# A change to a kernel

A Trainium2 kernel in raw Bass. Each change is traced through the code before it is run; then its result is given, and at the end why.

## The inputs

From the reference program:

~~~python
kernel_name = 'mk_gps_d1_gnn_r8_305a37'
~~~

The reference program's inputs, by name, type and shape:

~~~text
x: float32 [12500, 256]
src: int32 [200000]
dst: int32 [200000]
L0_gnn_weight: float32 [256, 256]
L0_gnn_attn_l: float32 [4, 64]
L0_gnn_attn_r: float32 [4, 64]
L0_mix_Wq: float32 [256, 256]
L0_mix_Wk: float32 [256, 256]
L0_mix_Wv: float32 [256, 256]
L0_mix_Wm: float32 [256, 256]
L0_mix_W1: float32 [512, 512]
L0_mix_W2: float32 [512, 256]
L0_mix_g1: float32 [256]
L0_mix_b1: float32 [256]
L0_mix_g2: float32 [256]
L0_mix_b2: float32 [256]
L0_ffn_sW1: float32 [256, 256]
L0_ffn_sb1: float32 [256]
L0_ffn_sW2: float32 [256, 128]
L0_ffn_sb2: float32 [128]
L0_ffn_sW3: float32 [128, 256]
L0_ffn_sb3: float32 [256]
L0_ffn_eW1: float32 [4, 256, 128]
L0_ffn_eb1: float32 [4, 128]
L0_ffn_eW2: float32 [4, 128, 64]
L0_ffn_eb2: float32 [4, 64]
L0_ffn_eW3: float32 [4, 64, 256]
L0_ffn_eb3: float32 [4, 256]
L0_ffn_gW: float32 [256, 4]
L0_ffn_gb: float32 [4]
~~~

## The kernel

This version passes the check below. Parts that the changes do not touch are left out, as marked.

~~~python
from contextlib import ExitStack
import concourse.bass as bass
from concourse import mybir
F32 = mybir.dt.float32
F32R = mybir.dt.float32r
I32 = mybir.dt.int32
ALU = mybir.AluOpType
ACT = mybir.ActivationFunctionType
AXX = mybir.AxisListType.X
N_NODES = 12500
C = 256
HEADS, HEAD_CH = 4, 64
MIX_HEADS, MIX_CH = 8, 32
EXPERTS, TOPK = 4, 2
LN_EPS, ATT_EPS = 1e-5, 1e-6
P = 128
R = 125
T = 4
GR = R * T
NG = N_NODES // GR
CK = C // P
BANK = 512
XT_W = C + HEADS
XA_W = XT_W + HEADS
KX_W = C + 2
W_AT, W_TOTAL = {}, 0
for _name, _chunks, _cols in (("Wq", 2, 256), ("W1", 4, 512), ("W2", 4, 256), ("sW1", 2, 256), ("sW2", 2, 128),
                              ("sW3", 1, 256), ("eW1", 8, 128), ("eW2", 4, 128), ("eW3", 2, 256)):
    W_AT[_name] = (W_TOTAL, _cols)
    W_TOTAL += _chunks * _cols
SEMAPHORES = (
    "base", "den", "den_rows", "dx", "e1_lo", "e1_mm", "e1_relu", "e2_hi", "e2_lo", "e2_mm", "e2_relu", "e2g",
    "g_hi", "g_split", "gate_rows", "gates", "gath", "gb", "gnn", "gw", "h_lo", "h_mm", "h_relu", "hb_mm", "ident", "lg", "lg_mm", "lt_mm",
    "idx0", "idx1", "k_exp", "k_hi", "k_mm", "k_split", "kf", "kvT", "kv_mm", "kx", "kxT", "kxs", "kxt_mm", "mT",
    "mT_hi", "m_mm", "m_norm", "masks", "mt", "mv_m", "mv_x", "mv_x1", "mv_y", "mv_z", "out", "out_mm", "p1_act",
    "p1_dve", "p1_pe", "p1_pool", "q", "q_den", "q_exp", "q_min", "q_mm", "qz", "qz_hi", "rs_m", "rs_x", "rs_x1", "rs_y",
    "rs_z", "s1_lo", "s1_mm", "s1_relu", "s2_lo", "s2_mm", "s2_relu", "scaleT", "scale_t", "soft_exp", "soft_sub",
    "st0", "st1", "t", "tab0", "tab1", "tables", "top_exp", "w2", "w2_mean", "w_first", "w_hi", "w_later", "w_lo",
    "w_split1", "x0", "x1", "x1T", "x1T_hi", "x1t", "xT", "xT_hi", "x_norm", "x_split", "xmid", "xn1", "xr_hi",
    "xr_ones", "xt2", "xt_mm", "xts", "y", "y0", "y1", "zT", "z_hi", "z_norm", "zeroed", "zt",
)
FIRST_LOADS, LATER_LOADS = 4, 29
def gps_layer(nc, A):
    ctx = ExitStack()
    with ctx:
        def sb(name, shape, dt=F32, stack=ctx):
            return stack.enter_context(nc.sbuf_tensor(name, shape, dt))
        S = {name: ctx.enter_context(nc.semaphore("s_" + name)) for name in SEMAPHORES}
        def due(count):
            return not isinstance(count, int) or count > 0
        table_xt = nc.dram_tensor("table_xt", [N_NODES, XT_W], F32)
        table_al = nc.dram_tensor("table_al", [N_NODES, HEADS], F32)
        xt_rows = table_xt.ap().rearrange("(g p j) n -> g p j n", p=R, j=T)
        al_rows = table_al.ap().rearrange("(g p j) n -> g p j n", p=R, j=T)
        x_rows = A["x"].rearrange("(g p j) n -> g p j n", p=R, j=T)
        out_rows = A["out"].rearrange("(g p j) n -> g p j n", p=R, j=T)
        src_rows = A["src"][0:N_NODES].rearrange("(g p j) -> g p j", p=R, j=T)
        dst_rows = A["dst"][0:N_NODES].rearrange("(g p j) -> g p j", p=R, j=T)
        ident = sb("ident", [P, P])
        w_hi = sb("w_hi", [P, W_TOTAL], F32R)
        w_lo = sb("w_lo", [P, W_TOTAL], F32R)
        out_bias = sb("out_bias", [P, C], F32R)
        gate_sel = sb("gate_sel", [P, 2, P], F32R)
        gate_w = sb("gate_w", [P, CK, 2, P], F32R)
        ksum_h = sb("ksum_h", [P, CK, MIX_HEADS])
        den_sel = sb("den_sel", [P, CK, P], F32R)
        g_hi = sb("g_hi", [P, CK, C], F32R)
        g_lo = sb("g_lo", [P, CK, C], F32R)
        g2_bc = sb("g2_bc", [R, C])
        b2_bc = sb("b2_bc", [R, C])
        h_bias = sb("h_bias", [P, 4])
        s1_bias = sb("s1_bias", [P, 2])
# ... lines 73 to 87 left out
        LX, LM, LY, LZ = (0, 4), 1, 2, 3
# ... lines 89 to 97 left out
        qf = sb("qf", [P, CK, GR])
        idx = [sb(f"idx{n}", [R, 2, T], I32) for n in range(2)]
        ctx1 = ExitStack()
        w_raw = sb("w_raw", [P, W_TOTAL], stack=ctx1)
# ... lines 102 to 135 left out
        h_hi = sb("h_hi", [P, 4, GR], F32R)
        h_lo = sb("h_lo", [P, 4, GR], F32R)
        z_hi = sb("z_hi", [P, CK, GR], F32R)
        z_lo = sb("z_lo", [P, CK, GR], F32R)
# ... lines 140 to 156 left out
        top_hi = sb("top_hi", [R, T, EXPERTS], F32R)
        gnn = sb("gnn", [R, T, HEAD_CH])
        psum = ctx.enter_context(nc.psum_tensor("psum", [P, 8, BANK], F32))
        def colT(b, n=None):
            return psum[:, b, 0:GR] if n is None else psum[:, b:b + n, 0:GR]
        def rowt(b, j):
            return psum[0:R, b + j // 2, (j % 2) * C:(j % 2 + 1) * C]
        def rows4(b):
            return psum[0:R, b:b + 2, :].rearrange("p b (j n) -> p (b j) n", j=2)
        def wslice(t, name, chunk, lo=0, n=None):
            at, cols = W_AT[name]
            at += chunk * cols + lo
            return t[:, at:at + (cols if n is None else n)]
        def split_mm(pe, out, w, x, first, last):
            (wh, wl), (xh, xl) = w, x
            pe.matmul(out, wh, xh, start=first, stop=False)
            pe.matmul(out, wh, xl, start=False, stop=False)
            return pe.matmul(out, wl, xh, start=False, stop=last)
        block = ctx.enter_context(nc.Block())
        def steps(eng, step, first, last):
            turns = (last - first) // 2
            with eng.Fori(first, first + 2 * turns, 2) as i:
                step(i, first % 2)
                step(i + 1, (first + 1) % 2)
            for i in range(first + 2 * turns, last):
                step(i, i % 2)
        def dma16(v, par):
            return 16 * (v // 2 + 1) if isinstance(v, int) else 8 * (v - par) + 16
        def load_idx(sp, v, par):
            sp.dma_start(idx[par][:, 0, :], src_rows[v]).then_inc(S[f"idx{par}"], 16)
            sp.dma_start(idx[par][:, 1, :], dst_rows[v]).then_inc(S[f"idx{par}"], 16)
        def wr(name, chunks):
            at, cols = W_AT[name]
            return w_raw[:, at:at + chunks * cols].rearrange("p (c n) -> p c n", c=chunks)
        def rows_of(name):
            return A[name].rearrange("(c p) n -> p c n", p=P)
        def column(name):
            return A[name].rearrange("(c p) -> p c", p=P)
# ... lines 195 to 199 left out
        def enter_phase2(eng):
            eng.wait_ge(S["p1_pe"], 1)
            eng.wait_ge(S["p1_act"], 1)
            eng.wait_ge(S["p1_dve"], 1)
            eng.wait_ge(S["p1_pool"], 1)
            eng.wait_ge(S["tables"], 1)
        @block.sync
        def _(sp):
            def load_x(v, par, prefix):
                sp.dma_start(xb[par][:], x_rows[v]).then_inc(S[f"{prefix}{par}"], 16)
# ... lines 210 to 220 left out
            def load(to, of):
                sp.dma_start(to, of, allow_slow_non_contiguous=True).then_inc(S["w_later"], 16)
# ... lines 223 to 228 left out
            load(wr("eW1", 8), A["L0_ffn_eW1"].rearrange("e (c p) n -> p (e c) n", p=P))
            load(wr("eW3", 2), A["L0_ffn_eW3"].rearrange("e g n -> (e g) n").rearrange("(q p) n -> p q n", p=P))
            load(gw_raw[:], rows_of("L0_ffn_gW"))
            load(wv[:], rows_of("L0_mix_Wv"))
            load(wm[:], rows_of("L0_mix_Wm"))
            load(g1_col[:], column("L0_mix_g1"))
            load(b1_col[:], column("L0_mix_b1"))
            load(s1_bias[:], column("L0_ffn_sb1"))
            load(s2_bias[:], column("L0_ffn_sb2"))
            load(e1_bias[:], A["L0_ffn_eb1"].rearrange("e p -> p e"))
            load(e2_bias[:], A["L0_ffn_eb2"].rearrange("e g -> (e g)").rearrange("(q p) -> p q", p=P))
            load(g2_bc[:], A["L0_mix_g2"].partition_broadcast(R))
            load(b2_bc[:], A["L0_mix_b2"].partition_broadcast(R))
            for e in range(EXPERTS):
                load(ew2_halves[:, e, e % 2, :], A["L0_ffn_eW2"][e])
            for at in (0, 32, 64):
                load(ob_raw[at:at + EXPERTS, :], A["L0_ffn_eb3"])
                load(ob_raw[at + EXPERTS:at + EXPERTS + 1, :], A["L0_ffn_sb3"].rearrange("(o n) -> o n", o=1))
            def phase1(v, par):
                if not isinstance(v, int) or v + 3 < NG:
                    sp.wait_ge(S["xn1"], T * (v + 2))
                    load_x(v + 3, 1 - par, "x")
                elif v + 2 <= NG:
                    sp.wait_ge(S["xn1"], T * (v + 2))
                    load_x((v + 3) % 2, (v + 3) % 2, "y")
                    load_idx(sp, (v + 3) % 2, (v + 3) % 2)
                sp.wait_ge(S["xts"], 2 * (v + 1))
                sp.dma_start(xt_rows[v], xts[par][:, :, 0:XT_W]).then_inc(S[f"tab{par}"], 16)
                sp.dma_start(al_rows[v], xts[par][:, :, XT_W:XA_W]).then_inc(S[f"tab{par}"], 16)
            steps(sp, phase1, 0, NG - 5)
            for v in range(NG - 5, NG):
                phase1(v, v % 2)
            sp.wait_ge(S["tab0"], 32 * ((NG + 1) // 2))
            sp.wait_ge(S["tab1"], 32 * (NG // 2))
            sp.nop().then_inc(S["tables"], 1)
            enter_phase2(sp)
            sp.dma_start(gb_bc[:], A["L0_ffn_gb"].partition_broadcast(R)).then_inc(S["gw"], 16)
            def phase2(i, par, a=True, c=True, more=True):
                if a and more:
                    sp.wait_ge(S["gath"], 128 * (i + 1))
                    load_idx(sp, i + 2, par)
                if c:
                    if due(i - 1):
                        sp.wait_ge(S["out"], i - 1)
                    sp.dma_start(out_rows[i - 2], xmid[par][:]).then_inc(S[f"st{par}"], 16)
                if a and more:
                    sp.wait_ge(S["t"], i + 1)
                    load_x(i + 2, par, "y")
            phase2(0, 0, c=False)
            phase2(1, 1, c=False)
            steps(sp, phase2, 2, NG - 2)
            for i in range(NG - 2, NG + 2):
                phase2(i, i % 2, a=i < NG, more=False)
            sp.wait_ge(S["st0"], 16 * ((NG + 1) // 2))
            sp.wait_ge(S["st1"], 16 * (NG // 2))
        @block.tensor
        def _(pe):
            def transposes(src, b, done, norm=None, before=0):
                for j in range(T):
                    if norm is not None:
                        pe.wait_ge(S[norm], before + j + 1)
                    for c in range(CK):
                        last = pe.transpose(psum[:, b + c, j * R:(j + 1) * R], src[:, j, c * P:(c + 1) * P],
                                            ident[0:R, 0:R])
                last.then_inc(S[done], 1)
            def tile(t, c, j):
                return t[:, c, j * R:(j + 1) * R]
            def p1_transpose(v, par):
                if due(v):
                    pe.wait_ge(S["x1T"], v)
                transposes(xn1[par], 0, "x1t", "xn1", T * v)
            def p1_k(v, par):
                pe.wait_ge(S["x1T"], v + 1)
                if due(v):
                    pe.wait_ge(S["kf"], v)
                for j in range(T):
                    for c in range(CK):
                        last = split_mm(pe, rowt(2, j), (tile(x1T_hi[par], c, j), tile(x1T_lo[par], c, j)),
                                        (wk_hi[:, c, :], wk_lo[:, c, :]), c == 0, c == CK - 1)
                last.then_inc(S["k_mm"], 1)
            def p1_table(v, par, pair):
                if due(2 * v + pair):
                    pe.wait_ge(S["xts"], 2 * v + pair)
                for j in (2 * pair, 2 * pair + 1):
                    for c in range(CK):
                        last = split_mm(pe, psum[0:R, 4 + j % 2, 0:XA_W],
                                        (tile(x1T_hi[par], c, j), tile(x1T_lo[par], c, j)),
                                        (wx_hi[:, c, :], wx_lo[:, c, :]), c == 0, c == CK - 1)
                last.then_inc(S["xt_mm"], 1)
            def p1_kx(v, par, pair, first=False, last=False):
                if pair == 0:
                    pe.wait_ge(S["k_split"], v + 1)
                    pe.wait_ge(S["x_split"], v + 1)
                for j in (2 * pair, 2 * pair + 1):
                    for q in range(CK):
                        end = split_mm(pe, psum[:, 6 + q, 0:KX_W],
                                       (k_hi[par][:, j, q * P:(q + 1) * P], k_lo[par][:, j, q * P:(q + 1) * P]),
                                       (xr_hi[par][:, j, :], xr_lo[par][:, j, :]),
                                       first and j == 0, last and j == T - 1)
                if pair == 1:
                    end.then_inc(S["kx"], 1)
            def phase1(v, par, kx=True, more=True):
                p1_k(v, par)
                if more:
                    p1_transpose(v + 1, 1 - par)
                for pair in range(2):
                    p1_table(v, par, pair)
                    if kx:
                        p1_kx(v - 1, 1 - par, pair, first=isinstance(v, int) and v == 1)
            def hidden(name, chunk, o, b, x, n=CK):
                for c in range(n):
                    last = split_mm(pe, colT(b), (wslice(w_hi, name, chunk + c, o * P, P),
                                                  wslice(w_lo, name, chunk + c, o * P, P)),
                                    (x[0][:, c, :], x[1][:, c, :]), c == 0, c == n - 1)
                return last
            def p2_transpose_x(i):
                transposes(row_n, 2, "xt2", "x_norm", T * i)
            def p2_q(i):
                pe.wait_ge(S["xT"], i + 1)
                for q in range(CK):
                    last = hidden("Wq", 0, q, 6 + q, (xT_hi, xT_lo))
                last.then_inc(S["q_mm"], 1)
            def p2_den(i):
                pe.wait_ge(S["q"], i + 1)
                for j in range(T):
                    for q in range(CK):
                        last = pe.matmul(psum[0:R, 6, j * MIX_HEADS:(j + 1) * MIX_HEADS], tile(qf, q, j),
                                         ksum_h[:, q, :], start=q == 0, stop=q == CK - 1)
                last.then_inc(S["den"], 1)
            pe.wait_ge(S["ident"], 1)
            p1_transpose(0, 0)
            pe.wait_ge(S["w_split1"], 1)
            phase1(0, 0, kx=False)
            phase1(1, 1)
            steps(pe, phase1, 2, NG - 1)
            phase1(NG - 1, (NG - 1) % 2, more=False)
            pe.wait_ge(S["w_later"], 16 * LATER_LOADS)
            for o in range(4):
                for c in range(CK):
                    last = pe.matmul(psum[:, 0, o:o + 1], wslice(w_raw, "W1", 2 + c, o * P, P), b1_col[:, c:c + 1],
                                     start=c == 0, stop=c == CK - 1)
            last.then_inc(S["hb_mm"], 1)
            for pair in range(2):
                p1_kx(NG - 1, (NG - 1) % 2, pair, last=True)
# ... lines 373 to 375 left out
            for c in range(CK):
                for q in range(CK):
                    last = pe.transpose(psum[:, 4 + c, q * P:(q + 1) * P], kx[:, q, c * P:(c + 1) * P], ident[:])
            last.then_inc(S["kxt_mm"], 1)
            pe.wait_ge(S["kxT"], 1)
# ... lines 381 to 391 left out
            def w1_part(half, o, b, x):
                for c in range(CK):
                    k = 2 * half + c
                    last = split_mm(pe, colT(b), (wslice(w_hi, "W1", k, o * P, P), wslice(w_lo, "W1", k, o * P, P)),
                                    (x[0][:, c, :], x[1][:, c, :]), k == 0, k == 3)
                return last
            def w2_pair(i, pair, c):
                if pair == 0:
                    if due(2 * i):
                        pe.wait_ge(S["h_lo"], 2 * i)
                if c:
                    if pair == 1:
# ... lines 404 to 406 left out
                for j in (2 * pair, 2 * pair + 1):
                    for k in range(4):
                        last = split_mm(pe, rowt(0, j), (tile(h_hi, k, j), tile(h_lo, k, j)),
                                        (wslice(w_hi, "W2", k), wslice(w_lo, "W2", k)), k == 0, k == 3)
                last.then_inc(S["w2"], 1)
            def phase2(i, par, a=True, b=True, c=True, started=False):
                xT, mT, zT = (xT_hi, xT_lo), (mT_hi, mT_lo), (z_hi, z_lo)
                def transpose_scales():
                    if c:
                        if due(i - 1):
                            pe.wait_ge(S["gate_rows"], i - 1)
                    if a:
                        pe.wait_ge(S["den_rows"], i + 1)
                    elif b:
                        if due(4 * (i - 1) + 4):
                            pe.wait_ge(S["h_relu"], 4 * (i - 1) + 4)
                    for j in range(T):
                        last = pe.transpose(psum[:, 7, j * R:(j + 1) * R], scale_rows[:, j, :], ident[0:R, 0:R])
                    last.then_inc(S["scale_t"], 1)
                def logits_of_z():
                    for c in range(CK):
                        pe.matmul(colT(1), gate_w[:, c, 0, :], z_hi[:, c, :], start=c == 0, stop=False)
                        last = pe.matmul(colT(1), gate_w[:, c, 1, :], z_lo[:, c, :], start=False, stop=c == CK - 1)
                    return last
                def hidden_of_xn():
                    w1_part(0, 0, 4, xT)
                    w1_part(0, 1, 5, xT)
                if b:
# ... lines 435 to 441 left out
                    for o in range(2):
                        w1_part(1, o, 4 + o, mT).then_inc(S["h_mm"], 1)
                if c:
                    if not b:
# ... lines 446 to 448 left out
                if b:
                    for o in range(2, 4):
                        w1_part(1, o, 4 + o, mT).then_inc(S["h_mm"], 1)
                if a and not started:
                    if due(i - 2):
                        pe.wait_ge(S["out"], i - 2)
                    p2_transpose_x(i)
                if c:
                    if due(i - 1):
                        pe.wait_ge(S["zT"], i - 1)
                    if b:
                        if due(4 * (i - 1) + 2):
                            pe.wait_ge(S["h_relu"], 4 * (i - 1) + 2)
                    else:
                        if due(2 * (i - 2)):
                            pe.wait_ge(S["e2g"], 2 * (i - 2))
                    hidden("sW1", 0, 0, 5, zT).then_inc(S["s1_mm"], 1)
                    logits_of_z().then_inc(S["lg_mm"], 1)
                    hidden("sW1", 0, 1, 0, zT).then_inc(S["s1_mm"], 1)
                if a and not started:
                    if b:
                        if due(4 * (i - 1) + 4):
                            pe.wait_ge(S["h_relu"], 4 * (i - 1) + 4)
                    p2_q(i)
                if c:
                    if not a:
                        if due(i - 2):
                            pe.wait_ge(S["out"], i - 2)
                    pe.wait_ge(S["lg"], i - 1)
                    for e in range(EXPERTS):
                        if e == 2:
                            pe.wait_ge(S["s1_relu"], 2 * (i - 2) + 1)
                            for j in range(T):
                                last = pe.transpose(psum[0:R, 5, j * P:(j + 1) * P], logitsT[:, j * R:(j + 1) * R],
                                                    ident[:])
                            last.then_inc(S["lt_mm"], 1)
                        hidden("eW1", 2 * e, 0, 1 + e, zT).then_inc(S["e1_mm"], 1)
                if b and not c:
# ... lines 487 to 505 left out
                if c:
# ... lines 507 to 519 left out
                    for q in range(2):
                        last = pe.matmul(colT(4 + q), gate_sel[:, q, :], scaleT[:], start=True, stop=True)
                    last.then_inc(S["gb"], 1)
                if a:
                    if not c:
                        if b:
                            if due(4 * (i - 1) + 2):
                                pe.wait_ge(S["h_relu"], 4 * (i - 1) + 2)
                        hidden_of_xn()
                    pe.wait_ge(S["qz"], i + 1)
# ... lines 530 to 556 left out
            p2_den(0)
            pe.wait_ge(S["g_split"], 1)
            phase2(0, 0, b=False, c=False, started=True)
            phase2(1, 1, c=False)
# ... lines 561 to 565 left out
        def _(act):
            def normalize(out, src, which, done):
                for j in range(T):
                    act.activation(out[:, j, :], src(j), ACT.Identity, bias=nm[which][:, j:j + 1],
                                   scale=rs[which][:, j:j + 1]).then_inc(S[done], 1)
            def p1_norm(v, par):
                act.wait_ge(S["rs_x1"], v + 1)
                if due(v - 1):
                    act.wait_ge(S["x1t"], v - 1)
                if due(v - 1):
                    act.wait_ge(S["x_split"], v - 1)
                normalize(xn1[par], lambda j: xb[par][:, j, :], LX[par], "xn1")
            def p1_copyT(v, par):
                act.wait_ge(S["x1t"], v + 1)
                if due(2 * (v - 1)):
                    act.wait_ge(S["xt_mm"], 2 * (v - 1))
                act.activation(x1T_hi[par][:], colT(0, 2), ACT.Copy).then_inc(S["x1T_hi"], 1)
            def phase1(v, par, more=2):
                act.wait_ge(S["k_mm"], v + 1)
                if due(v):
                    act.wait_ge(S["k_split"], v)
                act.activation(kf[:], rows4(2), ACT.Exp).then_inc(S["k_exp"], 1)
                if more >= 1:
                    p1_copyT(v + 1, 1 - par)
                for pair in range(2):
                    act.wait_ge(S["xt_mm"], 2 * v + pair + 1)
                    if pair == 0:
                        if due(2 * dma16(v - 2, par)):
                            act.wait_ge(S[f"tab{par}"], 2 * dma16(v - 2, par))
                    act.activation(xts[par][:, 2 * pair:2 * pair + 2, :], psum[0:R, 4:6, 0:XA_W],
                                   ACT.Copy).then_inc(S["xts"], 1)
                if more >= 2:
                    p1_norm(v + 2, par)
# ... lines 599 to 618 left out
            def p2_norm_x(i, par):
                act.wait_ge(S["rs_x"], i + 1)
                normalize(row_n, lambda j: xb[par][:, j, :], LX[par], "x_norm")
            def p2_copy_xT(i):
                act.wait_ge(S["xt2"], i + 1)
                act.activation(xT_hi[:], colT(2, 2), ACT.Copy).then_inc(S["xT_hi"], 1)
            def p2_exp(i):
                act.wait_ge(S["q_min"], i + 1)
                act.activation(qf[:], qf[:], ACT.Exp).then_inc(S["q_exp"], 1)
# ... lines 628 to 633 left out
            act.activation(g_hi[:], psum[:, 5, :].rearrange("p (q n) -> p q n", q=CK),
                           ACT.Copy).then_inc(S["g_hi"], 1)
            act.drain().then_inc(S["p1_act"], 1)
            def relu_split(out, hi, b, bias, count, mm, done):
                if due(count):
                    act.wait_ge(S[mm], count)
                act.activation(out, colT(b), ACT.Relu, bias=bias)
                act.activation(hi, colT(b), ACT.Relu, bias=bias).then_inc(S[done], 1)
            def copy_scales(i):
                act.wait_ge(S["scale_t"], i + 1)
                act.activation(scaleT[:], colT(7), ACT.Copy).then_inc(S["scaleT"], 1)
            def soft_exp(i, a, c):
                act.wait_ge(S["soft_sub"], i + 1)
                part = soft[:, 0 if c else 1:2 if a else 1, :, :]
                act.activation(part, part, ACT.Exp).then_inc(S["soft_exp"], 1)
            def phase2(i, par, a=True, b=True, c=True, started=False):
# ... lines 650 to 685 left out
                if c:
                    if due(i - 2):
                        act.wait_ge(S["s2_lo"], i - 2)
                    for o in range(2):
                        relu_split(relu[2][:, o, :], s1_hi[:, o, :], 5 if o == 0 else 0, s1_bias[:, o:o + 1],
                                   2 * (i - 2) + o + 1, "s1_mm", "s1_relu")
                        if o == 0:
                            act.wait_ge(S["lg_mm"], i - 1)
                            act.activation(logitsT[:], colT(1), ACT.Copy).then_inc(S["lg"], 1)
                if a and not started:
                    p2_exp(i)
                if c:
                    for e in range(EXPERTS):
                        if e == 0:
                            if b:
                                act.wait_ge(S["h_lo"], 2 * (i - 1) + 1)
                            else:
                                act.wait_ge(S["e2_lo"], i - 2)
                        if e == 2:
                            if b:
                                act.wait_ge(S["h_lo"], 2 * (i - 1) + 2)
                            else:
                                act.wait_ge(S["e1_lo"], 2 * (i - 2))
# ... lines 709 to 712 left out
                    if due(i - 1):
                        act.wait_ge(S["gates"], i - 1)
                    act.activation(top_e[:], soft[:, 0, :, :], ACT.Exp).then_inc(S["top_exp"], 1)
                if a:
# ... lines 717 to 739 left out
                if a:
                    act.wait_ge(S["rs_m"], i + 1)
                    act.wait_ge(S["xt2"], i + 1)
                    normalize(row_n, lambda j: rowt(6, j), LM, "m_norm")
                if a and not c:
                    soft_exp(i, a, c)
            enter_phase2(act)
# ... lines 747 to 753 left out
        def _(dve):
            tt, ts, stt = dve.tensor_tensor, dve.tensor_scalar, dve.scalar_tensor_tensor
            def stats(which, tiles, src):
                for j in tiles:
                    dve.bn_stats(bn[which % 4][:, j, :], src(j))
            def aggregate(which, done):
                dve.drain()
                for j in range(T):
                    last = dve.bn_aggr(mv[which][:, j, :], bn[which % 4][:, j, :])
                last.then_inc(S[done], 1)
            def p1_stats(v, par):
                dve.drain()
                if due(dma16(v, par)):
                    dve.wait_ge(S[f"x{par}"], dma16(v, par))
                if due(v - 1):
                    dve.wait_ge(S["rs_x1"], v - 1)
                stats(LX[par], range(T), lambda j: xb[par][:, j, :])
                aggregate(LX[par], "mv_x1")
# ... lines 772 to 786 left out
            def p1_lowT(v, par):
                dve.wait_ge(S["x1T_hi"], v + 1)
                tt(x1T_lo[par][:], colT(0, 2), x1T_hi[par][:], ALU.subtract).then_inc(S["x1T"], 1)
            def phase1(v, par, more=2):
                if more >= 2:
                    p1_stats(v + 2, par)
                if due(v - 1):
                    dve.wait_ge(S["kx"], v - 1)
                dve.wait_ge(S["xn1"], T * (v + 1))
                if isinstance(v, int) and v < 2:
                    dve.wait_ge(S["xr_ones"], 1)
                dve.tensor_copy(xr_hi[par][:, :, 0:C], xn1[par][:]).then_inc(S["xr_hi"], 1)
                dve.wait_ge(S["k_exp"], v + 1)
                ts(kf[:], kf[:], 1.0, None, ALU.min)
                if more >= 1:
                    p1_lowT(v + 1, 1 - par)
                dve.drain()
                stt(kf[:], rows4(2), 1.0, kf[:], ALU.add, ALU.max).then_inc(S["kf"], 1)
                dve.drain()
                dve.tensor_copy(k_hi[par][:], kf[:]).then_inc(S["k_hi"], 1)
# ... lines 807 to 812 left out
            def small_constants():
# ... lines 814 to 819 left out
                for e in range(EXPERTS):
                    tt(gate_sel[:, e // 2, e % 2 * HEAD_CH:(e % 2 + 1) * HEAD_CH],
                       ident[:, e:e + 1].broadcast_to([P, HEAD_CH]),
                       ident[:, 32 + e:33 + e].broadcast_to([P, HEAD_CH]), ALU.add)
                per = MIX_HEADS // CK
                for h in range(MIX_HEADS):
                    tt(den_sel[:, h // per, h % per * MIX_CH:(h % per + 1) * MIX_CH],
                       ident[:, 8 + h:9 + h].broadcast_to([P, MIX_CH]),
                       ident[:, 40 + h:41 + h].broadcast_to([P, MIX_CH]), ALU.add)
                dve.wait_ge(S["zeroed"], 1)
                dve.tensor_copy(gate_w[:, :, 0, 0:EXPERTS], gw_raw[:])
# ... lines 831 to 842 left out
            def second_parts(n):
                dve.wait_ge(S["w_hi"], n + 1)
                lo, hi = plain_parts[n]
                tt(w_lo[:, lo:hi], w_raw[:, lo:hi], w_hi[:, lo:hi], ALU.subtract).then_inc(S["w_lo"], 1)
                if n == 1:
                    for k in range(4):
                        stt(wslice(w_lo, "W2", k), wslice(w_raw, "W2", k), w2_nmean[:, k:k + 1],
                            wslice(w_hi, "W2", k), ALU.add, ALU.subtract)
            def x_stats(v, par):
                if due(dma16(v, par)):
                    dve.wait_ge(S[f"y{par}"], dma16(v, par))
                if due(v - 1):
                    dve.wait_ge(S["rs_x"], v - 1)
                stats(LX[par], range(T), lambda j: xb[par][:, j, :])
                aggregate(LX[par], "mv_x")
            def p2_lowT(i):
                dve.wait_ge(S["xT_hi"], i + 1)
                tt(xT_lo[:], colT(2, 2), xT_hi[:], ALU.subtract).then_inc(S["xT"], 1)
            def p2_feature(i):
                dve.wait_ge(S["q_mm"], i + 1)
                if due(2 * i):
                    dve.wait_ge(S["qz_hi"], 2 * i)
                ts(qf[:], colT(6, 2), 0.0, None, ALU.min).then_inc(S["q_min"], 1)
                dve.wait_ge(S["q_exp"], i + 1)
                stt(qf[:], colT(6, 2), 0.0, qf[:], ALU.max, ALU.add).then_inc(S["q"], 1)
            for v in range(NG - 3, NG):
                if v == NG - 1:
                    dve.wait_ge(S["rs_x1"], NG)
                    x_stats(0, 0)
                phase1(v, v % 2, more=NG - 1 - v)
                if v == NG - 3:
                    small_constants()
                else:
                    second_parts(v - (NG - 3) - 1)
            second_parts(2)
            dve.wait_ge(S["kx"], NG)
            dve.tensor_copy(kx[:], psum[:, 6:8, 0:KX_W]).then_inc(S["kxs"], 1)
            for c in range(CK):
                stt(wslice(w_lo, "W1", 2 + c), wslice(w_raw, "W1", 2 + c), g1_col[:, c:c + 1],
                    wslice(w_hi, "W1", 2 + c), ALU.mult, ALU.subtract)
            p2_lowT(0)
            dve.wait_ge(S["hb_mm"], 1)
            dve.tensor_copy(h_bias[:], psum[:, 0, 0:4])
            dve.drain()
            per = MIX_HEADS // CK
            for q in range(CK):
                ts(ksum_h[:, q, q * per:(q + 1) * per], head_mask[:, 0:P:MIX_CH], kx[:, q, C:C + 1], None, ALU.mult)
            dve.wait_ge(S["kv_mm"], 1)
            for q in range(CK):
                last = tt(kvT[:, q, :], psum[:, 1, q * P:(q + 1) * P], head_mask[:], ALU.mult)
            last.then_inc(S["kvT"], 1)
            p2_feature(0)
            dve.wait_ge(S["g_hi"], 1)
            tt(g_lo[:], psum[:, 5, :].rearrange("p (q n) -> p q n", q=CK), g_hi[:],
               ALU.subtract).then_inc(S["g_split"], 1)
            dve.drain().then_inc(S["p1_dve"], 1)
            def soft_chain_in(i, par, a, c):
                if a:
                    dve.wait_ge(S["gath"], 128 * (i + 1))
                    tt(soft[:, 1, :, :], ag[par][:], xg[par][:, :, C:C + HEADS], ALU.add)
                    dve.drain()
                if c:
                    dve.wait_ge(S["lt_mm"], i - 1)
                    rows = psum[0:R, 5, :].rearrange("p (j n) -> p j n", j=T)
                    tt(soft[:, 0, :, :], rows[:, :, EXPERTS:2 * EXPERTS],
                       gb_bc[:].unsqueeze(1).broadcast_to([R, T, EXPERTS]), ALU.add)
                    dve.drain()
                    tt(soft[:, 0, :, :], rows[:, :, 0:EXPERTS], soft[:, 0, :, :], ALU.add)
                if a:
                    stt(soft[:, 1, :, :], soft[:, 1, :, :], 0.01, soft[:, 1, :, :], ALU.mult, ALU.max)
                s, m = soft_views(a, c)
                dve.drain()
                dve.reduce_max(m, s, AXX)
                dve.drain()
                tt(s, s, m.unsqueeze(3).broadcast_to(s.shape), ALU.subtract).then_inc(S["soft_sub"], 1)
            def soft_views(a, c):
                lo, hi = (0 if c else 1), (2 if a else 1)
                return soft[:, lo:hi, :, :], soft_s[:, lo:hi, :]
            def soft_chain_out(i, a, c):
                s, m = soft_views(a, c)
                dve.wait_ge(S["soft_exp"], i + 1)
                dve.reduce_sum(m, s, AXX)
                dve.drain()
                dve.reciprocal(m, m)
                dve.drain()
                last = tt(s, s, m.unsqueeze(3).broadcast_to(s.shape), ALU.mult)
                if c:
                    last.then_inc(S["gates"], 1)
                dve.drain()
            def compare(i):
                g = soft[:, 0, :, :]
                for n, op in enumerate((ALU.is_ge, ALU.is_gt)):
                    tt(cmpb[:, :, :, n, :], g.unsqueeze(2).broadcast_to([R, T, EXPERTS, EXPERTS]),
                       g.unsqueeze(3).broadcast_to([R, T, EXPERTS, EXPERTS]), op)
                dve.drain()
                cm = cmpb[:].rearrange("p t e n j -> p t (e n j)")
                tt(cm, cm, beats[:].rearrange("p e n j -> p (e n j)").unsqueeze(1).broadcast_to(
                    [R, T, 2 * EXPERTS * EXPERTS]), ALU.mult)
                dve.drain()
                dve.reduce_sum(rank[:], cmpb[:].rearrange("p t e n j -> p t e (n j)"), AXX)
            def top_weights(i):
# ... lines 944 to 958 left out
                for at in (0, 64):
                    dve.tensor_copy(scale_rows[:, :, at:at + EXPERTS], top_hi[:])
                tt(scale_rows[:, :, 32:32 + EXPERTS], top_e[:], top_hi[:], ALU.subtract).then_inc(S["gate_rows"], 1)
            def one_over_den(i):
                dve.wait_ge(S["den"], i + 1)
                ts(rden[:], psum[0:R, 6, 0:T * MIX_HEADS].rearrange("p (j h) -> p j h", j=T), ATT_EPS, None, ALU.add)
                dve.drain()
                dve.reciprocal(rden[:], rden[:])
                dve.drain()
                dve.tensor_copy(rden_hi[:], rden[:])
                dve.drain()
                dve.tensor_copy(scale_rows[:, :, 8:8 + MIX_HEADS], rden_hi[:])
                tt(scale_rows[:, :, 40:40 + MIX_HEADS], rden[:], rden_hi[:], ALU.subtract).then_inc(S["den_rows"], 1)
            def y_stats_end(i):
                if due(2 * i):
                    dve.wait_ge(S["w2"], 2 * i)
                stats(LY, (2, 3), lambda j: rowt(0, j))
                aggregate(LY, "mv_y")
            def residual(v, par, tiles):
                for j in tiles:
                    last = stt(base[:, j, :], xb[par][:, j, :], rs1[par][:, j:j + 1], b2_bc[:], ALU.mult, ALU.add)
                if T - 1 in tiles:
                    last.then_inc(S["t"], 1)
            def graph_layer(v, par):
# ... lines 983 to 985 left out
                for h in range(HEADS):
                    for j in range(T):
                        part = xg[par][:, j, h * HEAD_CH:(h + 1) * HEAD_CH]
                        al = soft[:, 1, j, h:h + 1]
                        if h == 0:
                            last = ts(gnn[:, j, :], part, al, nm[LX[par]][:, j:j + 1], ALU.mult, ALU.add)
                        else:
                            last = stt(gnn[:, j, :], part, al, gnn[:, j, :], ALU.mult, ALU.add)
                    if h == HEADS - 1:
                        last.then_inc(S["gnn"], 1)
                    dve.drain()
            def phase2(i, par, a=True, b=True, c=True, more=True, started=False):
                if b:
                    residual(i - 1, 1 - par, (0,))
# ... lines 1000 to 1007 left out
                if b:
                    residual(i - 1, 1 - par, (1, 2, 3))
                if a and not started:
                    p2_lowT(i)
                if a and not started:
                    p2_feature(i)
                if c:
# ... lines 1015 to 1018 left out
                if a:
                    one_over_den(i)
                if a and more:
                    x_stats(i + 1, 1 - par)
                if b:
# ... lines 1024 to 1027 left out
                    stats(LY, (0, 1), lambda j: rowt(0, j))
                if b and not c:
                    y_stats_end(i)
                if a:
# ... lines 1032 to 1037 left out
                    last.then_inc(S["qz"], 1)
                if b and c:
                    y_stats_end(i)
                if c:
                    if due(2 * (i - 1)):
                        dve.wait_ge(S["e2_relu"], 2 * (i - 1))
                    if due(i - 1):
                        dve.wait_ge(S["gb"], i - 1)
                    for q in range(2):
                        tt(relu[0][:, q, :], relu[0][:, q, :], colT(4 + q), ALU.mult).then_inc(S["e2g"], 1)
# ... lines 1048 to 1054 left out
                if c:
                    for q in range(2):
                        if due(2 * (i - 2) + q + 1):
                            dve.wait_ge(S["e2_hi"], 2 * (i - 2) + q + 1)
                        last = tt(h_lo[:, q, :], relu[0][:, q, :], h_hi[:, q, :], ALU.subtract)
                    last.then_inc(S["e2_lo"], 1)
                if b:
                    if due(i):
                        dve.wait_ge(S["rs_y"], i)
                    if due(dma16(i - 3, 1 - par)):
                        dve.wait_ge(S[f"st{1 - par}"], dma16(i - 3, 1 - par))
                    for j in range(T):
                        last = stt(xmid[1 - par][:, j, :], rowt(0, j), rs[LY][:, j:j + 1], g2_bc[:],
# ... lines 1068 to 1077 left out
                    aggregate(LZ, "mv_z")
                if a and not c:
                    dve.drain()
                    soft_chain_in(i, par, a, c)
# ... lines 1082 to 1089 left out
            phase2(1, 1, c=False)
            dve.wait_ge(S["gw"], 16)
            phase2(2, 0)
            steps(dve, phase2, 3, NG - 1)
            phase2(NG - 1, (NG - 1) % 2, more=False)
            phase2(NG, NG % 2, a=False)
            phase2(NG + 1, (NG + 1) % 2, a=False, b=False)
        @block.gpsimd
        def _(pool):
            ptt, pts = pool.tensor_tensor, pool.tensor_scalar
            def rstd(which, mvs, count, done, plus_one=None):
                if due(count):
                    pool.wait_ge(S[mvs], count)
                ptt(veps[which][:], mv[which][:, :, 1], eps[:], ALU.add)
                pts(nmean[which][:], mv[which][:, :, 0], -1.0, None, ALU.mult)
                pool.drain()
                ptt(rs[which][:], veps[which][:], neg_half[:], ALU.pow)
                pool.drain()
                if plus_one is not None:
                    pts(plus_one[:], rs[which][:], 1.0, None, ALU.add)
                ptt(nm[which][:], nmean[which][:], rs[which][:], ALU.mult).then_inc(S[done], 1)
            pool.memset(ident[:], 0.0)
            pool.memset(neg_half[:], -0.5)
            pool.memset(eps[:], LN_EPS)
            pool.drain()
            pool.affine_select(out=ident[:], in_=ident[:], compare_op=ALU.not_equal, fill=1.0, base=0,
                               pattern=[[-1, P]], channel_multiplier=1).then_inc(S["ident"], 1)
            rstd(LX[0], "mv_x1", 1, "rs_x1")
            pool.memset(ew2_raw, 0.0)
            pool.memset(gate_w[:].bitcast(F32), 0.0)
            pool.memset(out_bias[:].bitcast(F32), 0.0).then_inc(S["zeroed"], 1)
            for n in range(2):
                pool.memset(xr_hi[n][:, :, C:C + 1].bitcast(F32), 1.0)
                pool.memset(xr_hi[n][:, :, C + 1:C + 2].bitcast(F32), 0.0)
                last = pool.memset(xr_lo[n][:, :, C:C + 2].bitcast(F32), 0.0)
            last.then_inc(S["xr_ones"], 1)
            def p1_rstd(v, par):
                if due(T * (v - 1)):
                    pool.wait_ge(S["xn1"], T * (v - 1))
                rstd(LX[par], "mv_x1", v + 1, "rs_x1")
            def phase1(v, par, more=True):
                if more:
                    p1_rstd(v + 2, par)
                pool.wait_ge(S["xr_hi"], v + 1)
                if due(v - 1):
                    pool.wait_ge(S["kx"], v - 1)
                ptt(xr_lo[par][:, :, 0:C], xn1[par][:], xr_hi[par][:, :, 0:C], ALU.subtract).then_inc(S["x_split"], 1)
                pool.wait_ge(S["k_hi"], v + 1)
                ptt(k_lo[par][:], kf[:], k_hi[par][:], ALU.subtract).then_inc(S["k_split"], 1)
            p1_rstd(1, 1)
            phase1(0, 0)
            pool.memset(beats[:], 1.0)
            pool.memset(scale_rows[:], 0.0)
            pool.drain()
            for at in (0, 64):
                pool.memset(scale_rows[:, :, at + EXPERTS:at + EXPERTS + 1], 1.0)
            for n, sign in ((0, 1), (1, -1)):
                last = pool.affine_select(out=beats[:, :, n, :], in_=beats[:, :, n, :], compare_op=ALU.is_gt, fill=0.0,
                                          base=0, pattern=[[sign, EXPERTS], [-sign, EXPERTS]], channel_multiplier=0)
            last.then_inc(S["masks"], 1)
            phase1(1, 1)
            steps(pool, phase1, 2, NG - 3)
            def rs_of_x(v, par):
                if due(2 * dma16(v, par)):
                    pool.wait_ge(S[f"idx{par}"], 2 * dma16(v, par))
                if due(v - 1):
                    pool.wait_ge(S["t"], v - 1)
                if due(v - 1):
                    pool.wait_ge(S["gnn"], v - 1)
                rstd(LX[par], "mv_x", v + 1, "rs_x", plus_one=rs1[par])
            for v in range(NG - 3, NG):
                if v == NG - 1:
                    pool.wait_ge(S["xn1"], T * NG)
                    rs_of_x(0, 0)
                phase1(v, v % 2, more=v + 2 < NG)
            pool.drain().then_inc(S["p1_pool"], 1)
            def gathers(par):
                for j in range(T):
                    pool.indirect_dma_start(xg[par][:, j, :], None, table_xt.ap(), bass.IndirectOffsetOnAxis(
                        idx[par][:, 1, j:j + 1], 0)).then_inc(S["gath"], 16)
                    pool.indirect_dma_start(ag[par][:, j, :], None, table_al.ap(), bass.IndirectOffsetOnAxis(
                        idx[par][:, 0, j:j + 1], 0)).then_inc(S["gath"], 16)
            def low(out, src, hi, done):
                ptt(out, src, hi, ALU.subtract).then_inc(S[done], 1)
            def phase2(i, par, a=True, b=True, c=True, more=True):
                if a:
                    gathers(par)
                if b:
                    for n in range(2):
                        if due(4 * (i - 1) + 2 * n + 2):
                            pool.wait_ge(S["h_relu"], 4 * (i - 1) + 2 * n + 2)
                        low(h_lo[:, 2 * n:2 * n + 2, :], relu[n][:], h_hi[:, 2 * n:2 * n + 2, :], "h_lo")
                if c:
                    if due(2 * (i - 1)):
                        pool.wait_ge(S["s1_relu"], 2 * (i - 1))
                    low(s1_lo[:], relu[2][:], s1_hi[:], "s1_lo")
                if b:
                    if due(i):
                        pool.wait_ge(S["t"], i)
                    if due(i):
                        pool.wait_ge(S["gnn"], i)
                    bv = base[:].rearrange("p j (h d) -> p j h d", h=HEADS)
                    ptt(bv, bv, gnn[:].unsqueeze(2).broadcast_to([R, T, HEADS, HEAD_CH]),
                        ALU.add).then_inc(S["base"], 1)
                if c:
                    for n in range(2):
                        if due(4 * (i - 2) + 2 * n + 2):
                            pool.wait_ge(S["e1_relu"], 4 * (i - 2) + 2 * n + 2)
                        low(e1_lo[:, 2 * n:2 * n + 2, :], relu[n][:], e1_hi[:, 2 * n:2 * n + 2, :], "e1_lo")
                if a and more:
                    rs_of_x(i + 1, 1 - par)
                if b:
                    if due(i - 1):
                        pool.wait_ge(S["y"], i - 1)
                    rstd(LY, "mv_y", i, "rs_y")
                if c:
                    if due(i - 1):
                        pool.wait_ge(S["s2_relu"], i - 1)
                    low(s2_lo[:], relu[2][:, 0, :], s2_hi[:], "s2_lo")
                if a:
                    if due(T * i):
                        pool.wait_ge(S["m_norm"], T * i)
                    rstd(LM, "mv_m", i + 1, "rs_m")
                if b:
                    if due(T * (i - 1)):
                        pool.wait_ge(S["z_norm"], T * (i - 1))
                    rstd(LZ, "mv_z", i, "rs_z")
            enter_phase2(pool)
            phase2(0, 0, b=False, c=False)
            phase2(1, 1, c=False)
            phase2(2, 0)
            steps(pool, phase2, 3, NG - 1)
            phase2(NG - 1, (NG - 1) % 2, more=False)
            phase2(NG, NG % 2, a=False)
            phase2(NG + 1, (NG + 1) % 2, a=False, b=False)
_INS = ["x", "src", "dst", "L0_gnn_weight", "L0_gnn_attn_l", "L0_gnn_attn_r", "L0_mix_Wq", "L0_mix_Wk", "L0_mix_Wv",
        "L0_mix_Wm", "L0_mix_W1", "L0_mix_W2", "L0_mix_g1", "L0_mix_b1", "L0_mix_g2", "L0_mix_b2", "L0_ffn_sW1",
        "L0_ffn_sb1", "L0_ffn_sW2", "L0_ffn_sb2", "L0_ffn_sW3", "L0_ffn_sb3", "L0_ffn_eW1", "L0_ffn_eb1",
        "L0_ffn_eW2", "L0_ffn_eb2", "L0_ffn_eW3", "L0_ffn_eb3", "L0_ffn_gW", "L0_ffn_gb"]
def kernel(**inputs):
    import numpy as np
    import concourse.bacc as bacc
    from concourse.bass_utils import run_bass_kernel_spmd
    nc = bacc.Bacc("TRN2", target_bir_lowering=False, num_devices=1)
    arrays, aps = {}, {}
    for name in _INS:
        a = np.ascontiguousarray(inputs[name])
        arrays[f"in_{name}"] = a
        aps[name] = nc.dram_tensor(f"in_{name}", a.shape, mybir.dt.from_np(a.dtype), kind="ExternalInput").ap()
    aps["out"] = nc.dram_tensor("out_0", (N_NODES, C), F32, kind="ExternalOutput").ap()
    gps_layer(nc, aps)
    r = run_bass_kernel_spmd(nc, [arrays], core_ids=[0])
    return r.results[0]["out_0"]
~~~

## The check

Each version is built for the chip and then run in the instruction-level simulator with its race detector on. The run must end, and the outputs must be finite and agree with the reference within bounds. A version can fail by a data race, a semaphore race, a deadlock, NaN or inf, wrong values, a read of memory that it has not written, or a refusal by the build. The simulator fills memory that was never written with NaN and refuses most reads of bytes that still belong to an earlier tile.

## Change 1, to the kernel above

~~~diff
--- before.py
+++ after.py
@@ -30,7 +30,7 @@
     W_TOTAL += _chunks * _cols
 SEMAPHORES = (
     "base", "den", "den_rows", "dx", "e1_lo", "e1_mm", "e1_relu", "e2_hi", "e2_lo", "e2_mm", "e2_relu", "e2g",
-    "g_hi", "g_split", "gate_rows", "gates", "gath", "gb", "gnn", "gw", "h_lo", "h_mm", "h_relu", "hb_mm", "ident", "lg", "lg_mm", "lt_mm",
+    "g_hi", "g_split", "gate_rows", "gates", "gath0", "gath1", "gb", "gnn", "gw", "h_lo", "h_mm", "h_relu", "hb_mm", "ident", "lg", "lg_mm", "lt_mm",
     "idx0", "idx1", "k_exp", "k_hi", "k_mm", "k_split", "kf", "kvT", "kv_mm", "kx", "kxT", "kxs", "kxt_mm", "mT",
     "mT_hi", "m_mm", "m_norm", "masks", "mt", "mv_m", "mv_x", "mv_x1", "mv_y", "mv_z", "out", "out_mm", "p1_act",
     "p1_dve", "p1_pe", "p1_pool", "q", "q_den", "q_exp", "q_min", "q_mm", "qz", "qz_hi", "rs_m", "rs_x", "rs_x1", "rs_y",
@@ -265,7 +265,7 @@
             sp.dma_start(gb_bc[:], A["L0_ffn_gb"].partition_broadcast(R)).then_inc(S["gw"], 16)
             def phase2(i, par, a=True, c=True, more=True):
                 if a and more:
-                    sp.wait_ge(S["gath"], 128 * (i + 1))
+                    sp.wait_ge(S[f"gath{par}"], 8 * dma16(i, par))
                     load_idx(sp, i + 2, par)
                 if c:
                     if due(i - 1):
@@ -898,7 +898,7 @@
             dve.drain().then_inc(S["p1_dve"], 1)
             def soft_chain_in(i, par, a, c):
                 if a:
-                    dve.wait_ge(S["gath"], 128 * (i + 1))
+                    dve.wait_ge(S[f"gath{par}"], 8 * dma16(i, par))
                     tt(soft[:, 1, :, :], ag[par][:], xg[par][:, :, C:C + HEADS], ALU.add)
                     dve.drain()
                 if c:
@@ -1150,8 +1150,6 @@
             phase1(1, 1)
             steps(pool, phase1, 2, NG - 3)
             def rs_of_x(v, par):
-                if due(2 * dma16(v, par)):
-                    pool.wait_ge(S[f"idx{par}"], 2 * dma16(v, par))
                 if due(v - 1):
                     pool.wait_ge(S["t"], v - 1)
                 if due(v - 1):
@@ -1163,17 +1161,15 @@
                     rs_of_x(0, 0)
                 phase1(v, v % 2, more=v + 2 < NG)
             pool.drain().then_inc(S["p1_pool"], 1)
-            def gathers(par):
-                for j in range(T):
+            def gathers(v, par, tiles):
+                for j in tiles:
                     pool.indirect_dma_start(xg[par][:, j, :], None, table_xt.ap(), bass.IndirectOffsetOnAxis(
-                        idx[par][:, 1, j:j + 1], 0)).then_inc(S["gath"], 16)
+                        idx[par][:, 1, j:j + 1], 0)).then_inc(S[f"gath{par}"], 16)
                     pool.indirect_dma_start(ag[par][:, j, :], None, table_al.ap(), bass.IndirectOffsetOnAxis(
-                        idx[par][:, 0, j:j + 1], 0)).then_inc(S["gath"], 16)
+                        idx[par][:, 0, j:j + 1], 0)).then_inc(S[f"gath{par}"], 16)
             def low(out, src, hi, done):
                 ptt(out, src, hi, ALU.subtract).then_inc(S[done], 1)
             def phase2(i, par, a=True, b=True, c=True, more=True):
-                if a:
-                    gathers(par)
                 if b:
                     for n in range(2):
                         if due(4 * (i - 1) + 2 * n + 2):
@@ -1188,15 +1184,24 @@
                         pool.wait_ge(S["t"], i)
                     if due(i):
                         pool.wait_ge(S["gnn"], i)
+                    if a and more:
+                        pool.wait_ge(S[f"idx{1 - par}"], 2 * dma16(i + 1, 1 - par))
                     bv = base[:].rearrange("p j (h d) -> p j h d", h=HEADS)
                     ptt(bv, bv, gnn[:].unsqueeze(2).broadcast_to([R, T, HEADS, HEAD_CH]),
                         ALU.add).then_inc(S["base"], 1)
+                if a and more:
+                    if not b:
+                        pool.wait_ge(S[f"idx{1 - par}"], 2 * dma16(i + 1, 1 - par))
+                    gathers(i + 1, 1 - par, (0, 1))
                 if c:
                     for n in range(2):
                         if due(4 * (i - 2) + 2 * n + 2):
                             pool.wait_ge(S["e1_relu"], 4 * (i - 2) + 2 * n + 2)
                         low(e1_lo[:, 2 * n:2 * n + 2, :], relu[n][:], e1_hi[:, 2 * n:2 * n + 2, :], "e1_lo")
+                        if n == 0 and a and more:
+                            gathers(i + 1, 1 - par, (2,))
                 if a and more:
+                    gathers(i + 1, 1 - par, (3,) if c else (2, 3))
                     rs_of_x(i + 1, 1 - par)
                 if b:
                     if due(i - 1):
@@ -1215,6 +1220,8 @@
                         pool.wait_ge(S["z_norm"], T * (i - 1))
                     rstd(LZ, "mv_z", i, "rs_z")
             enter_phase2(pool)
+            pool.wait_ge(S["idx0"], 2 * dma16(0, 0))
+            gathers(0, 0, range(T))
             phase2(0, 0, b=False, c=False)
             phase2(1, 1, c=False)
             phase2(2, 0)
~~~

### Trace

1. The diff, hunk by hunk.
- Hunk 1: `gath` becomes `gath0` and `gath1`.
- Hunk 2 (SP): the wait before `load_idx(sp, i + 2, par)` becomes `gath{par} >= 8 * dma16(i, par)`.
- Hunk 3 (VectorE): the same wait stands before the read of `ag[par]` and `xg[par]` in `soft_chain_in`.
- Hunk 4 (GpSimd): `rs_of_x` loses its `idx{par}` wait.
- Hunk 5: `gathers(v, par, tiles)` increments `gath{par}`; the call at the top of `phase2` goes.
- Hunk 6: an `idx{1 - par}` wait and gathers of group `i + 1` into `xg[1 - par]` and `ag[1 - par]`, in three calls.
- Hunk 7: an `idx0` wait and `gathers(0, 0, range(T))` after `enter_phase2(pool)`.

2. Counts on `gath{par}`. NG = 12500 / 500 = 25. One group is 4 tiles × 2 DMAs × 16 = 128.
- Trip 0 (b and c false): tiles (0, 1), then (2, 3).
- Trip 1 (c false): tiles (0, 1), then (2, 3).
- Trips 2 to 23: tiles (0, 1), (2,) at `n == 0`, then (3,).
- Trip 24 has `more=False` and issues none.

Groups 1 to 24 come from trips 0 to 23, group 0 from hunk 7. `8 * dma16(i, par)` gives 128 for i = 0 and i = 1, 256 for i = 2, 8 × 96 = 768 for i = 11 (sixth odd group), and 8 × 208 = 1664 for i = 24 (13 even groups × 128). The loop form agrees: i = 3, par = 1 gives 8 × (8 × 2 + 16) = 256, the second odd group. `steps` passes the true parity, and `v` is unused in `gathers`.

3. Can a `gath{par}` wait be met by a later group's increments? The Trainium skill ("DMA: Bandwidth & Descriptors") warns that DMAs in flight on one semaphore can fill each other's count. Group i + 2 is issued in GpSimd trip i + 1 after `gnn >= i + 1` and after the `idx` wait for group i + 2. SP issues that index load only after passing its own `gath{par}` wait for group i, so group i + 2 cannot feed the SP wait. For VectorE, `gnn >= i + 1` means `graph_layer` of group i has finished; it reads `soft[:, 1]`, which `soft_chain_in(i)` writes after its `gath` wait. Group 2, issued in trip 1, sits behind `gnn >= 1`. Each threshold is reached only by the full set of groups up to i.

4. Index reads. Groups 0 and 1 are loaded in SP `phase1` at v = 23 ((v + 3) % 2 = 0) and v = 22 (1); there `v + 3 < 25` fails and `v + 2 <= 25` holds. Each load gives 32.
- Hunk 7 waits for `idx0 >= 32`.
- Trip 0 takes the `not b` branch: `idx1 >= 2 * dma16(1, 1)` = 32.
- Trip 1 waits for `idx0 >= 64`, the load by SP trip 0.
- Trip 23 waits for `idx0 >= 2 * 208` = 416, which is 13 loads; SP makes 1 in phase 1 and 12 on even trips 0 to 22.

Overwrite of `idx[par]` for group i + 2 follows `gath{par}` at the full count of group i, so those gathers have finished with the offsets. The next load on a parity cannot be in flight at GpSimd's `idx` wait, since it needs the gathers that follow that wait.

5. The removed wait in `rs_of_x`. `rstd` touches `mv`, `veps`, `nmean`, `rs`, `nm` and `rs1`, never `idx`. The wait served only the gathers that used to open the next trip, and step 4 accounts for each of those. The `t` and `gnn` waits in `rs_of_x` stay.

6. Can the earlier gathers overwrite `xg[1 - par]` or `ag[1 - par]` while group i − 1 is still read? The printed readers are `soft_chain_in` and `graph_layer`, both on VectorE. The last instruction of `graph_layer` increments `gnn`, with `dve.drain()` between heads and after the `ag` read. GpSimd trip i waits for `gnn >= i`, groups 0 to i − 1 done, a few lines above the first gather. In trip 11 that is `gnn >= 11` before group 12 lands on group 10's parity; correcting this, 1 − par = 0 holds group 10, covered already by `gnn >= 11`, which counts groups 0 to 10. So group i − 1 is exactly the last group counted. In trip 0 `xg[1]` has no phase 2 reader yet. The `ptt` on `base` stands between the waits and the first gather, and touches neither `xg` nor `idx`.

7. The tables and the phase change. `gathers(0, 0, ...)` comes after `enter_phase2(pool)`, which waits for `tables >= 1` and the four `p1_*` semaphores. SP raises `tables` after `tab0 >= 416` and `tab1 >= 384`, the full store counts, so the trailing `nop` follows waits and not an engine instruction. Any reuse of phase 1 space by `xg` is behind the same entry waits, and trip 0's gathers come later still.

8. Can the engines wait on each other in a cycle? GpSimd trip i now needs the index load of group i + 1, made at the top of SP trip i − 1. That needs group i − 1's gathers (GpSimd trip i − 2) and the end of SP trip i − 2, which waits for `out >= i - 3` and `t >= i - 1`. `t >= i` is already required two lines above in GpSimd trip i, and `out >= i - 3` is the output of group i − 4, which SP trip i − 2 stores. The old code needed the same load later in the same trip, in `rs_of_x(i + 1)`; between the new place of the wait and that one lie the `base` and `e1_lo` increments of trip i, which belong to groups i − 1 and i − 2, not to group i − 4. VectorE's wait for group i needs GpSimd trip i − 1 to issue tile 3, after `e1_relu >= 4 * (i - 3) + 4`. The old gathers of group i came at the top of trip i, after all of trip i − 1, so every gather is issued earlier than before. The place where `out` is incremented and the calls of `graph_layer` and `soft_chain_in` in the steady trips are left out.

9. Legality and end of run. The indirect DMAs keep their operands and stay on GpSimd; each increments by 16. One more semaphore brings the list to about 90, under the 256 on the core, of which some are reserved. The last group, 24, is waited for by `soft_chain_in(24)` at 1664 on `gath0`, and group 23 at 12 × 128 = 1536 on `gath1`, so no gather is left in flight at the end.

10. Weighing. Counts match on the first, middle and last trips, and every index read has its wait. The riskiest new access is the gather of group i + 1 into `xg[1 - par]` one trip early; `pool.wait_ge(S["gnn"], i)` closes it, with `pool.wait_ge(S[f"idx{1 - par}"], 2 * dma16(i + 1, 1 - par))` covering the offsets. The residual risk is how the later calls for tiles 2 and 3 inherit those waits. The forecast is a pass.

Verdict before the run: it passes the check (chance of passing: 82 in 100).

### Result

The version passed the check. It also gave the right result on a Trainium2 chip.

## Why change 1 passed

A near version failed with a semaphore race:

~~~text
SemaphoreRace: SP (I-184) waits for semaphore $116 s_gath >= 128, which can be met by Pool (I-4702) (incremented it to 16), Pool (I-4705) (incremented it to 32), Pool (I-4708) (incremented it to 48), Pool (I-4711) (incremented it to 64), Pool (I-4714) (incremented it to 80), Pool (I-4717) (incremented it to 96), Pool (I-4720) (incremented it to 112), Pool (I-4723) (incremented it to 128) and also by Pool (I-4727) (incremented it to 144), Pool (I-4730) (incremented it to 160), Pool (I-4733) (incremented it to 176), Pool (I-4736) (incremented it to 192), Pool (I-4739) (incremented it to 208), Pool (I-4742) (incremented it to 224), Pool (I-4745) (incremented it to 240), Pool (I-4748) (increment [cut]
~~~

From that version to this one:

~~~diff
--- before.py
+++ after.py
@@ -31,5 +31,5 @@
 SEMAPHORES = (
     "base", "den", "den_rows", "dx", "e1_lo", "e1_mm", "e1_relu", "e2_hi", "e2_lo", "e2_mm", "e2_relu", "e2g",
-    "g_hi", "g_split", "gate_rows", "gates", "gath", "gb", "gnn", "gw", "h_lo", "h_mm", "h_relu", "hb_mm", "ident", "lg", "lg_mm", "lt_mm",
+    "g_hi", "g_split", "gate_rows", "gates", "gath0", "gath1", "gb", "gnn", "gw", "h_lo", "h_mm", "h_relu", "hb_mm", "ident", "lg", "lg_mm", "lt_mm",
     "idx0", "idx1", "k_exp", "k_hi", "k_mm", "k_split", "kf", "kvT", "kv_mm", "kx", "kxT", "kxs", "kxt_mm", "mT",
     "mT_hi", "m_mm", "m_norm", "masks", "mt", "mv_m", "mv_x", "mv_x1", "mv_y", "mv_z", "out", "out_mm", "p1_act",
@@ -266,5 +266,5 @@
             def phase2(i, par, a=True, c=True, more=True):
                 if a and more:
-                    sp.wait_ge(S["gath"], 128 * (i + 1))
+                    sp.wait_ge(S[f"gath{par}"], 8 * dma16(i, par))
                     load_idx(sp, i + 2, par)
                 if c:
@@ -899,5 +899,5 @@
             def soft_chain_in(i, par, a, c):
                 if a:
-                    dve.wait_ge(S["gath"], 128 * (i + 1))
+                    dve.wait_ge(S[f"gath{par}"], 8 * dma16(i, par))
                     tt(soft[:, 1, :, :], ag[par][:], xg[par][:, :, C:C + HEADS], ALU.add)
                     dve.drain()
@@ -1165,7 +1165,7 @@
                 for j in tiles:
                     pool.indirect_dma_start(xg[par][:, j, :], None, table_xt.ap(), bass.IndirectOffsetOnAxis(
-                        idx[par][:, 1, j:j + 1], 0)).then_inc(S["gath"], 16)
+                        idx[par][:, 1, j:j + 1], 0)).then_inc(S[f"gath{par}"], 16)
                     pool.indirect_dma_start(ag[par][:, j, :], None, table_al.ap(), bass.IndirectOffsetOnAxis(
-                        idx[par][:, 0, j:j + 1], 0)).then_inc(S["gath"], 16)
+                        idx[par][:, 0, j:j + 1], 0)).then_inc(S[f"gath{par}"], 16)
             def low(out, src, hi, done):
                 ptt(out, src, hi, ALU.subtract).then_inc(S[done], 1)
~~~

The change issues group 0's eight gathers right after `enter_phase2(pool)` and then, in `phase2(0, 0, b=False, c=False)`, group 1's eight. Between the two groups stands only the wait on `idx1`, and the indices of both were loaded in phase 1, so both groups can be in flight together.

The rule is in the Trainium skill ("DMA: Bandwidth & Descriptors"): two DMAs in flight on one semaphore can fill each other's count, so each in-flight slot needs its own semaphore. The message agrees. With one `gath`, SP's wait `s_gath >= 128` could be met by the eight increments up to 128 and also by those from 144 on, likely group 1's gathers.

`S[f"gath{par}"]` with `8 * dma16(i, par)` closes this. Group 0 alone feeds `gath0` until group 2, which waits for `idx0 >= 64`, a load that SP issues only after `gath0 >= 128`.

The original kernel also had one `gath`. There `gathers(par)` opened trip i. The `idx` wait in `rs_of_x` protected SP only from group i + 2.

The trace in hindsight. Step 3 decided it: the per-parity counts are closed by the `idx` wait that follows SP's own `gath{par}` wait. It never named groups 0 and 1 in flight together, which the near version exposes.

Step 6 says "group i − 1 is exactly the last group counted" with group 10 at trip 11; trip 11 gathers group 12 over group 10, so the number is right, and `gnn >= i` counts groups 0 to i − 1, as stated. Step 9 says "about 90"; the changed list holds 119 names, still under the 256 on the core, of which some are reserved. Step 8's "every gather is issued earlier than before" is false for group 0, whose gathers already opened trip 0 right behind `enter_phase2(pool)`; it holds from group 1 on.

Steps 6 and 8 rested on left-out calls of `graph_layer` and `soft_chain_in` and on the unseen `out` increment. The pass settles step 10's doubt about tiles 2 and 3.

To carry over. When DMAs are issued a trip earlier, check whether two groups can now be in flight on one semaphore, the prologue and first trip included. If they can, and a wait counts only the first, give each buffer slot its own semaphore or order the later group behind that wait or behind the increments that it counted; with one semaphore per slot, the next group on that slot must be ordered, for each wait, behind the wait or behind the increments that it counted.
